# A change to a kernel

A Trainium2 kernel in raw Bass. Each change is traced through the code before it is run; then its result is given, and at the end why.

## The inputs

The reference program's inputs, by name, type and shape:

~~~text
x: float32 [8, 256, 128]
cond_8: float32 [8, 8]
L0_cond_W_base: float32 [128, 128]
L0_cond_b_base: float32 [128]
L0_cond_As: float32 [8, 16, 128]
L0_cond_Bs: float32 [8, 128, 16]
L0_ffn_ln1_w: float32 [128]
L0_ffn_ln1_b: float32 [128]
L0_ffn_ln2_w: float32 [128]
L0_ffn_ln2_b: float32 [128]
L0_ffn_smha_sim: float32 [128, 8]
L0_ffn_smha_gates: float32 [8]
L0_ffn_q_proj: float32 [8, 128, 128]
L0_ffn_k_proj: float32 [8, 128, 128]
L0_ffn_v_proj: float32 [8, 128, 128]
L0_ffn_o_proj: float32 [8, 128, 128]
L0_ffn_moe_sim: float32 [128, 8]
L0_ffn_moe_gates: float32 [8]
L0_ffn_w1: float32 [8, 128, 128]
L0_ffn_w2: float32 [8, 128, 128]
L1_cond_W_up: float32 [8, 256, 128]
L1_cond_b_up: float32 [8, 256]
L1_cond_W_gate: float32 [8, 256, 128]
L1_cond_b_gate: float32 [8, 256]
L1_cond_W_down: float32 [8, 128, 256]
L1_cond_b_down: float32 [8, 128]
L1_ffn_wg: float32 [128, 16]
L1_ffn_bg: float32 [16]
L1_ffn_w1: float32 [16, 128, 32]
L1_ffn_b1: float32 [16, 32]
L1_ffn_w2: float32 [16, 32, 128]
L1_ffn_b2: float32 [16, 128]
L1_ffn_gamma: float32 [128]
L1_ffn_beta: float32 [128]
L2_cond_skill_gate: float32 [8, 128, 512]
L2_cond_skill_up: float32 [8, 128, 512]
L2_cond_skill_down: float32 [8, 512, 128]
L2_cond_shared_gate: float32 [128, 512]
L2_cond_shared_up: float32 [128, 512]
L2_cond_shared_down: float32 [512, 128]
L2_ffn_phi_w: float32 [2048, 128]
L2_ffn_phi_b: float32 [2048]
L2_ffn_expert_w: float32 [64, 128, 128]
L2_ffn_expert_b: float32 [64, 128]
L3_cond_weight: float32 [8, 128, 128]
L3_cond_mask: float32 [128, 128]
L3_cond_bias: float32 [128]
L3_ffn_Wq: float32 [128, 128]
L3_ffn_Wk_c: float32 [128, 32]
L3_ffn_Wv_c: float32 [128, 32]
L3_ffn_Wk: float32 [32, 128]
L3_ffn_Wv: float32 [32, 128]
L3_ffn_Wo: float32 [128, 128]
L3_ffn_W_shared_in: float32 [128, 512]
L3_ffn_W_shared_out: float32 [256, 128]
L3_ffn_W1_shared: float32 [128, 512]
L3_ffn_W2_experts: float32 [8, 256, 128]
L3_ffn_Wg_gate: float32 [128, 2]
L3_ffn_We_gate: float32 [128, 8]
L3_ffn_group_bias: float32 [2]
L3_ffn_expert_bias: float32 [8]
L3_ffn_norm1_w: float32 [128]
L3_ffn_norm2_w: float32 [128]
~~~

## The kernel

This version passes the check below. Parts that the changes do not touch are left out, as marked.

~~~python
import numpy as np
import concourse.bass as bass
from concourse import mybir
from contextlib import ExitStack
F32 = mybir.dt.float32
BF16 = mybir.dt.bfloat16
U32 = mybir.dt.uint32
I32 = mybir.dt.int32
ALU = mybir.AluOpType
ACT = mybir.ActivationFunctionType
X = mybir.AxisListType.X
P = 128
T = 256
K = 2
NB = 8
U = 2
NI = NB // U
E = 8
EPS = 1e-5
RMS_EPS = 1e-6
NEG = -1e30
HEADS, DH = 16, 8
AVM = 64 + 8
STACK = 9 * DH
DC = 32
HALF = 1024
NSLOT = 64
PSLOT = 32
ST = 16
HEADW = 4 * P + NB + 4 + 4 * 8 + 2 * 16
SCALE0 = float(1.0 / np.sqrt(np.float32(P)))
SCALE3 = float(1.0 / np.sqrt(np.float32(DH)))
CONSTS = {}
def _constants():
    cols = []
    def put(name, a):
        a = np.asarray(a, np.float32)
        full = np.zeros((P, a.shape[1]), np.float32)
        full[:a.shape[0]] = a
        at = sum(c.shape[1] for c in cols)
        CONSTS[name] = (at, at + a.shape[1], a.shape[0])
        cols.append(full)
    k = np.arange(P)
    put("ident", np.eye(P))
    put("ones", np.ones((P, P)))
    put("causal", np.concatenate([np.where(k[None] <= k[:, None], 0, NEG), np.zeros((P, P)),
                                  np.where(k[None] <= k[:, None], 0, NEG)], 1))
    put("selR", (k[:, None] % 32 == 2 * (k[:, None] // 32) + np.arange(2 * P)[None] // P))
    put("samep", (k[:, None] % PSLOT == k[None] % PSLOT))
    pair = np.arange(0, DH, 2, dtype=np.float32) / np.float32(DH)
    inv = (np.float32(1.0) / np.float32(10000.0) ** pair).astype(np.float32)
    ang = np.arange(T, dtype=np.float32)[:, None] * inv[None]
    d = k % DH
    put("cos", np.cos(ang)[:, d // 2].T)
    put("sin", np.sin(ang)[:, d // 2].T * np.where(d % 2 == 0, -1, 1)[:, None])
    put("headg", (k[:, None] % 32 // DH == np.arange(4)[None]))
    c8 = np.arange(8 * P)[None]
    put("selM", (k[:, None] % 32 == 16 * (c8 // (4 * P)) + 4 * (c8 % (4 * P) // P) + c8 % P // 32))
    put("selD", (np.arange(64)[:, None] % 32 == np.arange(HALF)[None] // PSLOT))
    put("selP", (np.arange(64)[:, None] % PSLOT == k[None] % PSLOT))
    put("selG", ((k[:, None] % 32 < 8) & (k[:, None] % 4 == np.arange(4 * P)[None] // P)))
    put("ones3", np.ones((3, P)))
    put("later", np.tril(np.ones((3, 2)), -1))
    return np.concatenate(cols, 1)
_CONST_ARRAY = _constants()
NF32 = CONSTS["selM"][0]
NBF = CONSTS["ones3"][1] - NF32
ORDER_A = {
    "SP": """
# ... lines 70 to 79 left out
    UG0.5 SPR0.7 O1.6 UG1.5 QK.7 DN.5 NT1.6 SC.7 L1G.5 LOG1.6 VT.7 PT.7 MH0.6 AT.7 MH1.6 GTR1.6 SPR1.6 O1.7
    MOE.6 NT1.7 UG0.6 LOG1.7 MH0.7 UG1.6 MH1.7 GTR1.7 DN.6 SPR1.7 L1G.6 MOE.7 UG0.7 UG1.7 DN.7 L1G.7""",
    "ACT": """
    AF0.0 GX0.0 RX.0 GTR0.0 RW0.0 RW1.0 AF0.1 CV.0 QKC.0 EX.0 GX0.1 VC.0 PTC.0 GTR0.1 RW0.1 RW1.1 QKC.1 VC.1 AF1.0 AF0.2
    EX.1 PTC.1 GX1.0 GU0.0 GU1.0 GTR1.0 GX0.2 GTR0.2 AF1.1 SI0.0 RW0.2 RW1.2 SI1.0 GU0.1 AF0.3 GX1.1 GU1.1 DN.0
    QKC.2 GTR1.1 LX.0 GX0.3 EX.2 VC.2 PTC.2 GTR0.3 RW0.3 RW1.3 SI0.1 QKC.3 SI1.1 AF1.2 DN.1 EX.3 LX.1 AF0.4
    GX1.2 GU0.2 VC.3 PTC.3 GTR1.2 GU1.2 GX0.4 GTR0.4 AF1.3 SI0.2 RW0.4 RW1.4 SI1.2 GU0.3 DN.2 GU1.3 GX1.3 AF0.5
# ... lines 87 to 106 left out
ORDER_BD = {
# ... lines 108 to 209 left out
class Signals:
    def __init__(self, sem):
# ... lines 212 to 214 left out
        self.consts_loaded = sem("consts_loaded")
        self.spread_loaded = sem("spread_loaded")
        self.qk_loaded = sem("qk_loaded")
        self.cond_diff = sem("cond_diff")
        self.consts_bf = sem("consts_bf")
# ... lines 220 to 251 left out
        self.gate_ready = sem("gate_ready")
        self.gate_T = sem("gate_T")
        self.gateT_ready = sem("gateT_ready")
# ... lines 255 to 271 left out
        self.route_T = sem("route_T")
        self.mask_ready = sem("mask_ready")
        self.b_loaded = sem("b_loaded")
        self.phib_ready = sem("phib_ready")
        self.parts_stored = sem("parts_stored")
        self.parts_loaded = sem("parts_loaded")
        self.yr_ready = sem("yr_ready")
# ... lines 279 to 298 left out
        self.lg_mm = sem("lg_mm")
# ... lines 300 to 302 left out
        self.mdT_ready = sem("mdT_ready")
# ... lines 304 to 366 left out
def build(nc, A, out):
    with ExitStack() as ctx:
        def sb(name, shape, dt=F32):
            return ctx.enter_context(nc.sbuf_tensor(name, shape, dt))
        def per_stream(name, shape, dt=F32):
            return [sb(f"{name}{u}", shape, dt) for u in range(U)]
        PS = [ctx.enter_context(nc.psum_tensor(f"ps{u}", [P, 4, 512], F32)) for u in range(U)]
        PF = [PS[u][:, :, :].rearrange("p b c -> p (b c)") for u in range(U)]
        cst = sb("cst", [P, NF32])
        cbf = sb("cbf", [P, NBF], BF16)
        cpart = sb("cpart", [P, 2])
        condc = sb("condc", [P, NB, E])
        def con(name):
            a, b, rows = CONSTS[name]
            if a >= NF32:
                return cbf[0:rows, a - NF32:b - NF32]
            return cst[0:rows, a:b]
        ident, identb = con("ident"), sb("identb", [P, P], BF16)
        ones = con("ones")
        cos, sin = con("cos"), con("sin")
        arena_words = 35382
        arena = sb("arena", [P, arena_words])
        def region(first=0):
            at = [first]
            def take(shape, dt=F32):
                n = int(np.prod(shape[1:]))
                words = n if dt != BF16 else (n + 1) // 2
                v = arena[0:shape[0], at[0]:at[0] + words]
                at[0] += words
                assert at[0] <= arena_words, at[0]
                if dt != F32:
                    v = v.bitcast(dt)
                if len(shape) == 3:
                    v = v.rearrange("p (a b) -> p a b", a=shape[1])
                if len(shape) == 4:
                    v = v.rearrange("p (a b c) -> p a b c", a=shape[1], b=shape[2])
                return v
            return take
# ... lines 405 to 425 left out
        ta = region(NB * P + 2 * HALF + 8 * P + 4 + 2 * P + 2 + 12 * P)
# ... lines 427 to 429 left out
        def in_head(n):
            head_at[0] += n
            return head[:, head_at[0] - n:head_at[0]]
# ... lines 433 to 442 left out
        EXPW = 3 * T + 5
        wexp = [ta([P, EXPW]) for _ in range(U)]
        hsT = [yT[0][:, :, :], yT[1][:, :, :], ta([P, K, P])]
        def gate_pairs(shape):
            return [[ta(shape) for _ in range(U)] for _ in range(2)]
        nhT = [nT, [xC[u][:, :].rearrange("p (k d) -> p k d", k=K) for u in range(U)]]
        nrm, nsq = [nC, x1C], [sqC, y1C]
        gate_words = ta([P, NB * P])
        gate4 = [[gate_words[:, (2 * g + u) * T:(2 * g + u + 1) * T].rearrange("p (k c r) -> p k c r", k=K, c=4) for u in range(U)]
                 for g in range(2)]
        gateR = [ta([P, T]) for _ in range(2)]
        selR = con("selR").rearrange("k (h p) -> k h p", h=2)
        lnst, lnmv, lnva, lnrs = (gate_pairs(w) for w in ([P, K, 6], [P, K, 2], [P, K], [P, K]))
        gl_, gd, gs_, gm_ = (gate_pairs([P, K, E]) for _ in range(4))
        gss, grn, glow, gtop = (gate_pairs([P, K]) for _ in range(4))
# ... lines 458 to 462 left out
        cbf_f32 = both8m[:, 0:NBF]
# ... lines 464 to 472 left out
        tb = region()
        w3y = tb([P, NB, P])
        phiC = tb([P, 2 * HALF])
        l1w1, l1w2 = tb([P, 4, P]), tb([P, 4, P])
        l1b1 = tb([P, 4])
        l1b2 = tb([P, 2, P])
        l1g = tb([P, 2])
        shw = tb([P, 12, P])
        phib3 = tb([3, 2 * HALF], BF16)
        HID_AT = NB * P + 2 * HALF + 8 * P + 4 + 2 * P + 2 + 12 * P + HALF
        hid = [tb([P, 4, T]) for _ in range(NB)]
        skw = [tb([P, 2, 12, P]) for _ in range(U)]
# ... lines 485 to 489 left out
        phib_d = nc.dram_tensor("phib_scratch", (3, 2 * HALF), BF16).ap()
        nmd = tb([P, 16])
        nmd3 = [tb([P, P], BF16) for _ in range(2)]
        mdT = [tb([64, P], BF16) for _ in range(2)]
        dsum = tb([P, 32])
        nmc = tb([P, K, 4, 32])
        mcn = tb([P, K, 32])
# ... lines 497 to 499 left out
        rden = tb([P, K, 16])
        den_hi, den_lo, q_hi, q_lo, prod, rem = (H3[1][:, a, :].rearrange("p (k b e) -> p k b e", k=K, b=NB)
                                                 for a in range(6))
        rR, rRb = tb([P, T]), tb([P, T], BF16)
        rm8 = tb([P, 8])
        eD = [tb([P, K, HALF]) for _ in range(U)]
        td = region()
        csF = td([P, NB * P])
        td([P, 2 * HALF])
        ytl = td([P, ST, P])
# ... lines 510 to 535 left out
        EBB_AT = HID_AT + 10 * 2048 + 2048 + 2048 + 8 * P + 2 * P + 11 * ST + P
# ... lines 537 to 560 left out
        s = Signals(lambda name: ctx.enter_context(nc.semaphore(name)))
        out_stored = [s.out_stored0, s.out_stored1]
        second = [s.second0, s.second1]
        def at(b, n=1, k=0):
            return n * b + k + 1
        def loaded(b, dmas):
            return 16 * NI + 16 * dmas * (b // 2 + 1)
        def walk(order, step):
            for word in order.split():
                name, b = word.split(".")
                step(name, int(b))
        def nth(engine, steps, word):
            words = ORDER_A[engine].split()
            return sum(w.split(".")[0] in steps.split() for w in words[:words.index(word) + 1])
        w0_loads = [(w0[n], "L0_" + k) for n, k in (("q", "q_proj"), ("k", "k_proj"), ("v", "v_proj"), ("o", "o_proj"),
                                                    ("w1", "w1"), ("w2", "w2"))]
        FIRST = CONSTS["causal"][0]
        SPREAD = CONSTS["samep"][0]
        b_loads = [(l1w1, "l1w1"), (l1w2, "l1w2"), (l1b1, "l1b1"), (l1b2, "l1b2"), (l1g, "l1g"), (shw, "shared"),
                   (phiC, "phiC"), (phib, "phib"), (w3raw[:, :, :], "w3"), (mask3[:, :], "mask3")]
        c_loads = [(ebb, "expert_b")]
        d_loads = [(b3c, "bias3"), (wq, "Wq"), (wqs, "Wqs"), (wk, "Wk"),
# ... lines 583 to 587 left out
        def _(sp):
            sp.dma_start(head, A["head"]).then_inc(s.setup_loaded, 16)
            sp.dma_start(cst[:, 0:FIRST], A["consts_f"][:, 0:FIRST]).then_inc(s.setup_loaded, 16)
            for dst, src in w0_loads[:2]:
                sp.dma_start(dst, A[src]).then_inc(s.qk_loaded, 16)
            for dst in (cond, condc):
                sp.dma_start(dst[:, :, :], A["cond_bc"]).then_inc(s.spread_loaded, 16)
            sp.dma_start(cst[:, FIRST:SPREAD], A["consts_f"][:, FIRST:SPREAD]).then_inc(s.spread_loaded, 16)
            sp.dma_start(cbf_f32, A["consts_b"]).then_inc(s.consts_loaded, 16)
            sp.dma_start(cpart[:, :], A["consts_p"]).then_inc(s.consts_loaded, 16)
            for dst, src in w0_loads[2:]:
                sp.dma_start(dst, A[src]).then_inc(s.w0_loaded, 16)
            sp.dma_start(cst[:, SPREAD:], A["consts_f"][:, SPREAD:]).then_inc(s.b_loaded, 16)
            for dst, n in b_loads:
                sp.dma_start(dst, A[n]).then_inc(s.b_loaded, 16)
            sp.wait_ge(s.route_cond_ready, 1)
            def step_a(n, b):
                u = b % 2
                if n == "LE":
                    e = sp.value_load(idx[0:1, b, 0:1], min_val=0, max_val=E - 1)
                    if b >= 2:
                        sp.wait_ge(s.y1_ready, at(b - 2))
                    sp.dma_start(wexp[u], A["l1_experts"][e]).then_inc(second[u], 16)
            walk(ORDER_A["SP"], step_a)
            sp.wait_ge(s.a_done, 1)
            def step_b(n, b):
                u = b % 2
                if n == "LOAD":
                    chosen = [sp.value_load(idx[0:1, b, m:m + 1], min_val=0, max_val=E - 1) for m in range(2)]
                    if b >= 2:
                        sp.wait_ge(s.uC_mm, at(b - 2))
                    for m in range(2):
                        sp.dma_start(skw[u][:, m], A["skills"][chosen[m]]).then_inc(second[u], 16)
                if n in ("EWA", "EWB"):
                    h = ("EWA", "EWB").index(n)
                    sp.wait_ge(s.z_mm, at(4 * h + 3))
                    sp.dma_start(ew_c[h], A["expert_w"][h]).then_inc(s.ew_loaded, 16)
                if n == "EBD":
                    sp.wait_ge(s.xt_added, 4 * NB)
                    sp.wait_ge(s.mcT_ready, NB)
                    sp.wait_ge(s.selp_loaded, 16)
                    for dst, n in c_loads:
                        sp.dma_start(dst, A[n]).then_inc(s.c_loaded, 16)
                    for dst, n in d_loads:
                        sp.dma_start(dst, A[n]).then_inc(s.d_loaded, 16)
            def step_d(n, b):
                u = b % 2
                if n == "ST":
                    sp.wait_ge(s.out_ready, at(b))
                    sp.dma_start(out[b], xC[u][:, :]).then_inc(out_stored[u], 16)
            def step_bd(n, b):
                step_b(n, b)
                step_d(n, b)
            walk(ORDER_BD["SP"], step_bd)
            for u in range(2):
                sp.wait_ge(out_stored[u], 16 * NI)
            sp.sem_inc(s.stores_left, 1)
        @block.tensor
        def _(pe):
# ... lines 647 to 655 left out
            def step_a(n, b):
# ... lines 657 to 672 left out
                for g in range(2):
# ... lines 674 to 679 left out
                    if n == f"LOG{g}":
                        if b == 0:
                            pe.wait_ge(s.weff_ready, 2)
                        pe.wait_ge(s.nC_ready, nth("ACT", "AF0 AF1", f"AF{g}.{b}"))
                        for k in range(K):
                            mm(bank[:, k * 16:k * 16 + E], nrm[g][u][:, k * P:(k + 1) * P], sims[g], start=True, stop=True)
                        pe.wait_ge(s.sq_ready, nth("ACT", "AF0 AF1", f"AF{g}.{b}"))
                        for k in range(K):
                            last = mm(bank[:, k * 16 + E:k * 16 + E + 1], nsq[g][u][:, k * P:(k + 1) * P], ones[:, 0:1],
                                      start=True, stop=True)
                        last.then_inc(s.logit_mm, 1)
                    if n == f"GTR{g}":
                        pe.wait_ge(s.gate_ready, nth("DVE", "GE0 GE1", f"GE{g}.{b}"))
                        for k in range(K):
                            last = tr(bank[:, T + k * P:T + (k + 1) * P], gate4[g][u][:, k].rearrange("p c r -> p (c r)"), ident)
                        last.then_inc(s.gate_T, 1)
                    if n == f"SPR{g}":
                        pe.wait_ge(s.gateT_ready, nth("ACT", "GTR0 GTR1", f"GTR{g}.{b}"))
                        if g == 0 and b == 0:
                            pe.wait_ge(s.spread_loaded, 16 * 3)
                            pe.wait_ge(s.weff_ready, 3)
                        if g == 0 and b >= 2:
                            pe.wait_ge(s.hid_scaled, at(b - 2, 2, 1))
# ... lines 703 to 708 left out
                        last.then_inc(s.gate_bc, 1)
                if n == "QK":
                    if b == 0:
                        pe.wait_ge(s.qk_loaded, 32)
                    else:
                        pe.wait_ge(s.attn_scaled, at(b - 1, 2, 1))
                    for j, w in enumerate(("q", "k")):
# ... lines 716 to 799 left out
                    last.then_inc(s.l1_logit_mm, 1)
            walk(ORDER_A["PE"], step_a)
            pe.wait_ge(s.b_loaded, all_b)
            pe.wait_ge(s.consts_bf, 1)
            pe.wait_ge(s.a_done, 1)
            for b in range(NB):
                if b == 3:
# ... lines 807 to 814 left out
                        last = mm(PS[1][:, (2 * b + h) % 4, j * T:(j + 1) * T], l1w1[:, 2 * h + j, :], uR[:, b, :],
                                  start=True, stop=True)
                    last.then_inc(s.l1_hid_mm, 1)
            selM = con("selM").rearrange("k (a j p) -> k a j p", a=2, j=4)
            selD = con("selD")
            low, high = PS[0], PS[1]
            def step_b(n, b):
                u = b % 2
                pair = slice(32 * (b // 2), 32 * (b // 2) + 32)
                for h in range(2):
                    if n == f"BC{h}":
                        if h == 0:
                            if b == 0:
                                pe.wait_ge(s.mask_ready, 1)
                            else:
                                pe.wait_ge(s.zn_aff, at(b - 1))
                        else:
                            pe.wait_ge(s.l1_hid_ready, at(b, 2, 0))
                        for j in range(2):
                            last = mm(low[:, 1, j * T:(j + 1) * T], selM[pair, b % 2, 2 * h + j, :], rRb[pair, :], start=True, stop=True)
                        last.then_inc(s.l1_bc_mm, 1)
                if n == "Z":
                    pe.wait_ge(s.l1_hid_ready, at(b, 2, 1))
                    if b > 0:
                        pe.wait_ge(s.zn_ready, at(b - 1))
                    for k in range(K):
                        o = low[:, 0, k * P:(k + 1) * P]
                        for j in range(4):
                            mm(o, hid[b][:, j, k * P:(k + 1) * P], l1w2[:, j, :], start=j == 0, stop=False)
                        mm(o, rR[pair, k * P:(k + 1) * P], l1b2[pair, b % 2, :], start=False, stop=False)
                        last = mm(o, uR[:, b, k * P:(k + 1) * P], ident, start=False, stop=True)
                    last.then_inc(s.z_mm, 1)
                if n == "ZT":
# ... lines 848 to 886 left out
                for st_ in range(8):
                    h, k, c = st_ // 4, st_ // 2 % 2, st_ % 2
                    if n == f"LG{st_}":
                        if st_ < 2:
                            pe.wait_ge(s.uC_ready, at(b))
                            if b == 0:
                                pe.wait_ge(s.parts_loaded, 16)
                            else:
                                pe.wait_ge(s.eD_ready, at(b - 1, 8, 6 + c))
                        else:
                            pe.wait_ge(s.eD_ready, at(b, 8, st_ - 2))
                        col = h * HALF + c * 512
                        mm(high[:, c, :], uR[:, b, k * P:(k + 1) * P], phiC[:, col:col + 512], start=True, stop=False)
                        mm(high[:, c, :], con("ones3"), phib3[:, col:col + 512], start=False, stop=True).then_inc(s.lg_mm, 1)
                    if n == f"MT{st_}":
                        pe.wait_ge(s.md_ready, at(b, 8, st_))
                        if st_ > 0:
                            pe.wait_ge(s.mdT_ready, at(b, 8, st_ - 1))
                        elif b > 0:
                            pe.wait_ge(s.mcT_ready, at(b - 1))
                        tr(high[:, 3, P + 64 * c:P + 64 * (c + 1)].bitcast(BF16), nmd3[c], identb[:, :]).then_inc(s.md_T, 1)
                    if n == f"SH{st_}":
                        pe.wait_ge(s.mdT_ready, at(b, 8, st_))
                        pe.wait_ge(s.lg_read, at(b, 8, st_))
                        mm(high[:, c, :], mdT[c], selD[:, 0:512], start=False, stop=True,
# ... lines 912 to 1140 left out
            def step_bd(n, b):
                step_b(n, b)
                step_d(n, b)
            walk(ORDER_BD["PE"], step_bd)
        @block.scalar
        def _(act):
# ... lines 1147 to 1156 left out
            def step_a(n, b):
                u = b % 2
                for g in range(2):
# ... lines 1160 to 1172 left out
                    if n == f"GX{g}":
                        act.wait_ge(s.gdiff, nth("DVE", "GB0 GB1", f"GB{g}.{b}"))
                        av(gd[g][u], gd[g][u], ACT.Exp).then_inc(s.gexp, 1)
                    if n == f"GTR{g}":
                        act.wait_ge(s.gate_T, nth("PE", "GTR0 GTR1", f"GTR{g}.{b}"))
                        if b > 0:
                            act.wait_ge(s.gate_bc, nth("PE", "SPR0 SPR1", f"SPR{g}.{b - 1}"))
                        av(gateR[g], bank[:, T:2 * T], ACT.Copy).then_inc(s.gateT_ready, 1)
                for h in range(2):
                    if n == f"RW{h}":
                        act.wait_ge(s.gate_bc, nth("PE", "SPR0 SPR1", f"SPR0.{b}"))
                        if b >= 2:
                            act.wait_ge(s.attn_scaled, at(b - 2, 2, 1))
                        av(rwB[u][:, 4 * h:4 * h + 4, :].rearrange("p e t -> p (e t)"),
                           wide[:, 2 * h:2 * h + 2, :].rearrange("p c t -> p (c t)"), ACT.Copy).then_inc(s.gateB_ready, 1)
                    if n == f"GU{h}":
                        act.wait_ge(s.moe_hid, at(b, 2, h))
# ... lines 1190 to 1194 left out
                    act.wait_ge(s.cond_diff, 1)
                    av(cond[:, :, :], cond[:, :, :], ACT.Exp)
                    av(wsel[:, :, :], wsel[:, :, :], ACT.Exp).then_inc(s.sig_exp, 1)
                if n == "CV":
                    act.wait_ge(s.consts_loaded, 32)
                    av(cbf[:, :], cbf_f32, ACT.Copy)
                    av(identb[:, :], ident, ACT.Copy).then_inc(s.consts_bf, 1)
                if n == "QKC":
                    act.wait_ge(s.qk_mm, at(b))
                    if b >= 2:
                        act.wait_ge(s.score_mm, at(b - 2))
                    av(qkC[u].rearrange("p a t -> p (a t)"), mid, ACT.Copy).then_inc(s.qk_ready, 1)
                if n == "VC":
                    act.wait_ge(s.v_mm, at(b))
                    if b >= 2:
                        act.wait_ge(s.attn_mm, at(b - 2))
                    av(vT[u].rearrange("p k d -> p (k d)"), tail[:, 0:T], ACT.Copy).then_inc(s.v_ready, 1)
                if n == "EX":
                    act.wait_ge(s.mx_ready, at(b))
# ... lines 1214 to 1216 left out
                if n == "PTC":
                    act.wait_ge(s.prob_T, at(b))
                    if b >= 2:
                        act.wait_ge(s.attn_mm, at(b - 2))
                    av(attT[u], mid[:, 0:3 * P], ACT.Copy).then_inc(s.probT_ready, 1)
                for j in range(2):
                    if n == f"SI{j}":
# ... lines 1224 to 1243 left out
            def step_b(n, b):
                u = b % 2
                if n == "ZT":
                    act.wait_ge(s.zn_T, at(b))
                    if b >= 2:
                        act.wait_ge(s.x2_ready, at(b - 2))
                    av(sqC[u][:, :], low[:, 1, 0:T], ACT.Identity, scale=l1g[:, 0:1],
                       bias=l1g[:, 1:2]).then_inc(s.zn_aff, 1)
                for q in range(6):
                    if n == f"SG{q}":
                        act.wait_ge(s.sk_gate, at(b, 6, q))
                        if q == 0 and b >= 2:
                            act.wait_ge(s.uC_mm, at(b - 2))
                        av(H3[u][:, 2 * q:2 * q + 2, :].rearrange("p a t -> p (a t)"), low[:, 2, :],
                           ACT.Gelu_apprx_tanh).then_inc(s.sk_gelu, 1)
                if n == "UC":
                    act.wait_ge(s.uC_mm, at(b))
                    av(uR[:, b, :], low[:, 2, 0:T], ACT.Copy).then_inc(s.uC_ready, 1)
                if n == "UT":
                    act.wait_ge(s.uC_T, at(b))
                    if b >= 2:
                        act.wait_ge(s.xt_mm, at(b - 2, 4, 3))
                    av(uT[u].rearrange("p k d -> p (k d)"), low[:, 3, 0:T], ACT.Copy).then_inc(s.uT_ready, 1)
                for st_ in range(8):
                    h, k, c = st_ // 4, st_ // 2 % 2, st_ % 2
                    if n == f"MT{st_}":
                        act.wait_ge(s.md_T, at(b, 8, st_))
                        av(mdT[c], high[0:64, 3, P + 64 * c:P + 64 * (c + 1)].bitcast(BF16), ACT.Copy).then_inc(s.mdT_ready, 1)
                    if n == f"SH{st_}":
                        act.wait_ge(s.lg_shift, at(b, 8, st_))
                        if k == 0 and c == 0 and b > 0:
                            act.wait_ge(s.xt_mm, at(b - 1, 4, 2 * h + 1))
                        av(eD[h][:, k, c * 512:(c + 1) * 512], high[:, c, :], ACT.Exp).then_inc(s.eD_ready, 1)
                if n == "MC":
                    act.wait_ge(s.mc_T, at(b))
                    av(mcR[0:64, b, :], high[0:64, 3, 0:P].bitcast(BF16), ACT.Copy).then_inc(s.mcT_ready, 1)
                for h in range(2):
                    if n == f"JT{h}":
                        act.wait_ge(s.yn_ready, h + 1)
                        act.wait_ge(s.uC_mm, NB)
                        for t in range(8 * h, 8 * h + 8):
                            last = av(xn[:, t, :], xacc[:, t, :], ACT.Tanh, scale=rstd16[:, t:t + 1], bias=nb16[:, t:t + 1])
                        last.then_inc(s.xn_ready, 1)
                    if n == f"JN{h}":
                        act.wait_ge(s.xn_T, h + 1)
                        av(xnC[:, h * 1024:(h + 1) * 1024], PF[0][:, 1024:2048], ACT.Copy).then_inc(s.xn_copied, 1)
            low, scores = PS[0], PS[1]
            def step_d(n, b):
# ... lines 1292 to 1358 left out
            def step_bd(n, b):
                step_b(n, b)
                step_d(n, b)
            walk(ORDER_BD["ACT"], step_bd)
        @block.vector
        def _(dve):
            V = nc.vector
# ... lines 1366 to 1401 left out
            def step_a(n, b):
# ... lines 1403 to 1442 left out
                for g in range(2):
# ... lines 1444 to 1478 left out
                    if n == f"GB{g}":
# ... lines 1480 to 1491 left out
                        V.scalar_tensor_tensor(D, L, 0.0, top0.unsqueeze(2).to_broadcast(full), ALU.max,
                                               ALU.subtract).then_inc(s.gdiff, 1)
                        for k in range(K):
                            V.match_replace(S[:, k, :], m8[:, k, :], L[:, k, :], 9.0)
                        dr()
                        V.tensor_tensor(L, L, low0.unsqueeze(2).to_broadcast(full), ALU.is_gt)
                        dr()
                        V.scalar_tensor_tensor(S, S, 0.0, L, ALU.is_gt, ALU.mult)
                    if n == f"GE{g}":
                        D, S, den1 = gd[g][u], gs_[g][u], glow[g][u]
                        dr()
                        dve.wait_ge(s.gexp, nth("ACT", "GX0 GX1", f"GX{g}.{b}"))
                        if b >= 2:
                            dve.wait_ge(s.gate_T, nth("PE", "GTR0 GTR1", f"GTR{g}.{b - 2}"))
                        V.tensor_tensor(D, D, S, ALU.mult)
                        dr()
                        V.reduce_sum(den1, D, X)
                        dr()
                        V.reciprocal(den1, den1)
                        dr()
                        four = [P, K, 4, E]
                        V.tensor_tensor(gate4[g][u][:, :, :, 0:E], D.unsqueeze(2).to_broadcast(four),
                                        den1.unsqueeze(2).unsqueeze(3).to_broadcast(four), ALU.mult).then_inc(s.gate_ready, 1)
                for h in range(2):
                    half = slice(4 * h, 4 * h + 4)
                    if n == f"S8A{h}":
# ... lines 1518 to 1532 left out
                if n == "MXA":
                    dve.wait_ge(s.score_mm, at(b))
                    if b == 0:
                        dve.wait_ge(s.spread_loaded, 48)
                    if b >= 2:
                        dve.wait_ge(s.prob_T, at(b - 2))
# ... lines 1539 to 1615 left out
                dr()
            V.tensor_scalar(rR, rR, 0.0, None, ALU.is_lt)
            dr()
            V.tensor_copy(rRb, rR)
            dr().then_inc(s.mask_ready, 1)
            low, high = PS[0], PS[1]
            def step_b(n, b):
                u = b % 2
# ... lines 1624 to 1859 left out
            def step_bd(n, b):
                step_b(n, b)
                step_d(n, b)
            walk(ORDER_BD["DVE"], step_bd)
        @block.gpsimd
        def _(pool):
            G = nc.gpsimd
# ... lines 1867 to 1869 left out
            def step_a(n, b):
# ... lines 1871 to 1880 left out
                if n == "PH":
                    pool.wait_ge(s.b_loaded, all_b)
                    for j in range(3):
                        G.tensor_copy(phib_parts[:, j, :], phib)
                        pool.drain()
                        if j < 2:
                            G.tensor_tensor(phib, phib, phib_parts[:, j, :], ALU.subtract)
                            pool.drain()
                    pool.dma_start(phib_d.rearrange("j (p q) -> p j q", q=16), phib_parts[:, :, :]).then_inc(s.parts_stored, 16)
                if n == "PX":
                    pool.wait_ge(s.consts_bf, 1)
                    G.tensor_copy(selPx[0:64], con("selP").unsqueeze(1).to_broadcast([64, ST, P]))
                    pool.drain()
                    G.memset(mcR[64:67, :, :], 1.0)
                    pool.drain()
            walk(ORDER_A["POOL"], step_a)
            pool.wait_ge(s.a_done, 1)
            for c in range(2):
                G.memset(nmd3[c], 0.0)
            G.memset(mc3, 0.0)
            G.memset(xacc[:, :, :], 0.0)
            pool.drain().then_inc(s.phib_ready, 1)
            pool.wait_ge(s.parts_stored, 16)
            pool.dma_start(phib3, phib_d).then_inc(s.parts_loaded, 16)
            pool.dma_start(selPx[64:67].rearrange("k a p -> k (a p)"), phib_d).then_inc(s.selp_loaded, 16)
            def step_b(n, b):
                u = b % 2
                if n == "RSZ":
                    pool.wait_ge(s.zn_stats, 2 * NB + at(b))
                    G.tensor_scalar(varz[u], mv[u][:, :, 1], EPS, None, ALU.add)
                    pool.drain()
                    G.tensor_tensor(rstd[u][:, :], varz[u], half_neg, ALU.pow).then_inc(s.zn_rstd, 1)
                for h in range(2):
                    half = slice(8 * h, 8 * h + 8)
                    if n == f"JR{h}":
                        pool.wait_ge(s.xn_pre, h + 1)
                        G.tensor_scalar(var16[:, half], mv16[:, half, 1], EPS, None, ALU.add)
                        pool.drain()
                        G.tensor_tensor(rstd16[:, half], var16[:, half], neg16, ALU.pow).then_inc(s.yr_ready, 1)
                batches = [P, NB, P]
                if n == "W":
                    if b == 0:
                        pool.wait_ge(s.spread_loaded, 48)
                        G.tensor_tensor(w3raw[:, :, :], w3raw[:, :, :], mask3[:, :].unsqueeze(1).to_broadcast([P, E, P]), ALU.mult)
                    pool.drain()
                    y = condc[:, :, b:b + 1].to_broadcast(batches)
                    w = w3raw[:, b:b + 1, :].to_broadcast(batches)
                    G.tensor_tensor(wb3[:, :, :] if b == 0 else w3y[:, :, :], w, y, ALU.mult)
                if n == "WA" and b > 0:
                    pool.drain()
                    G.tensor_tensor(wb3[:, :, :], wb3[:, :, :], w3y[:, :, :], ALU.add)
                if n == "VZ":
                    pool.wait_ge(s.xt_added, 4 * NB)
                    G.memset(nmp, 0.0)
                    for c in range(2):
                        G.memset(V3[c], 0.0)
                    pool.drain()
                    for c in range(2):
                        G.memset(V3[c][:, :, :, DH:DH + 1], 1.0)
                    pool.drain().then_inc(s.wb3_ready, 1)
# ... lines 1941 to 1970 left out
            def step_bd(n, b):
                step_b(n, b)
                step_d(n, b)
            walk(ORDER_BD["POOL"], step_bd)
def _lay(a, *shape):
    return np.ascontiguousarray(a.reshape(*shape))
def kernel(**kw):
# ... lines 1978 to 1983 left out
    l1, l2, l3 = "L1_ffn_", "L2_cond_", "L3_ffn_"
# ... lines 1985 to 1993 left out
    shared = np.concatenate([cols4(v[l2 + "shared_gate"]), cols4(v[l2 + "shared_up"]),
                             v[l2 + "shared_down"].reshape(4, P, P).transpose(1, 0, 2)], 1)
    swap = np.arange(P) ^ 1
    ew = v["L2_ffn_expert_w"].transpose(1, 0, 2).reshape(P, 2, 32 * P).transpose(1, 0, 2)
    eb = np.repeat(v["L2_ffn_expert_b"].reshape(ST, 4, P).transpose(1, 0, 2), PSLOT, axis=0)
    phi = v["L2_ffn_phi_w"].T
    pairs = np.zeros((4, 2, 16, 2, P), np.float32)
    for a in range(2):
        pairs[:, a, :, a, :] = v[l1 + "b2"]
    pairs = pairs.reshape(P, 2, P)
    ca = _CONST_ARRAY
    A_np = {
        "x": v["x"].transpose(0, 2, 1),
# ... lines 2007 to 2016 left out
        "l1_experts": experts, "skills": skills, "shared": shared,
        "l1w1": v[l1 + "w1"].transpose(1, 0, 2).reshape(P, 4, P),
        "l1w2": v[l1 + "w2"].reshape(4, P, P).transpose(1, 0, 2),
        "l1b1": v[l1 + "b1"].reshape(4, P).T, "l1b2": pairs,
        "l1g": np.stack([v[l1 + "gamma"], v[l1 + "beta"]], 1),
        "phiC": phi, "phib": v["L2_ffn_phi_b"].reshape(P, 16),
        "expert_w": ew, "expert_b": eb,
# ... lines 2024 to 2036 left out
    A = {n: nc.dram_tensor("in_" + n, a.shape, F32, kind="ExternalInput").ap() for n, a in A_np.items()}
    out = nc.dram_tensor("out", (NB, P, T), F32, kind="ExternalOutput").ap()
# ... lines 2039 to 2042 left out
~~~

## The check

Each version is built for the chip and then run in the instruction-level simulator with its race detector on. The run must end, and the outputs must be finite and agree with the reference within bounds. A version can fail by a data race, a semaphore race, a deadlock, NaN or inf, wrong values, a read of memory that it has not written, or a refusal by the build. The simulator fills memory that was never written with NaN and refuses most reads of bytes that still belong to an earlier tile. The race detector takes semaphore waits and drains, with what follows from them, as order. Queue order serves between TensorE's matmuls and transposes, except in the row-tile case below; on another engine it does not order a compute instruction's write after an earlier compute instruction's read, whatever the distance. It also counts as data races, when nothing orders them, two engines on one PSUM bank and 32-partition quadrant, reads included; two matmuls from different row tiles of one tiling mode into one bank and quadrant; and two Pool instructions in which different Q7 cores both read or both write the same 16 partitions, the cores being counted from each operand's start partition. A wait on an engine's compute instruction covers its earlier compute instructions. Most reads of SBUF or PSUM bytes last written under another tensor's name are refused, padding included.

## Change 1, to the kernel above

~~~diff
--- before.py
+++ after.py
@@ -45,7 +45,6 @@
     put("ones", np.ones((P, P)))
     put("causal", np.concatenate([np.where(k[None] <= k[:, None], 0, NEG), np.zeros((P, P)),
                                   np.where(k[None] <= k[:, None], 0, NEG)], 1))
-    put("selR", (k[:, None] % 32 == 2 * (k[:, None] // 32) + np.arange(2 * P)[None] // P))
     put("samep", (k[:, None] % PSLOT == k[None] % PSLOT))
     pair = np.arange(0, DH, 2, dtype=np.float32) / np.float32(DH)
     inv = (np.float32(1.0) / np.float32(10000.0) ** pair).astype(np.float32)
@@ -54,8 +53,10 @@
     put("cos", np.cos(ang)[:, d // 2].T)
     put("sin", np.sin(ang)[:, d // 2].T * np.where(d % 2 == 0, -1, 1)[:, None])
     put("headg", (k[:, None] % 32 // DH == np.arange(4)[None]))
-    c8 = np.arange(8 * P)[None]
-    put("selM", (k[:, None] % 32 == 16 * (c8 // (4 * P)) + 4 * (c8 % (4 * P) // P) + c8 % P // 32))
+    put("rowb", (k[:, None] // 16 == np.arange(NB)[None]))
+    c4 = np.arange(4 * P)[None]
+    put("selR", (k[:, None] % 32 < 3 * E) & (k[:, None] % E == 2 * (k[:, None] // 32) + np.arange(2 * P)[None] // P))
+    put("selM", (k[:, None] % 16 == 4 * (c4 // P) + c4 % P // 32))
     put("selD", (np.arange(64)[:, None] % 32 == np.arange(HALF)[None] // PSLOT))
     put("selP", (np.arange(64)[:, None] % PSLOT == k[None] % PSLOT))
     put("selG", ((k[:, None] % 32 < 8) & (k[:, None] % 4 == np.arange(4 * P)[None] // P)))
@@ -63,7 +64,7 @@
     put("later", np.tril(np.ones((3, 2)), -1))
     return np.concatenate(cols, 1)
 _CONST_ARRAY = _constants()
-NF32 = CONSTS["selM"][0]
+NF32 = CONSTS["selR"][0]
 NBF = CONSTS["ones3"][1] - NF32
 ORDER_A = {
     "SP": """
@@ -80,7 +81,7 @@
     UG0.5 SPR0.7 O1.6 UG1.5 QK.7 DN.5 NT1.6 SC.7 L1G.5 LOG1.6 VT.7 PT.7 MH0.6 AT.7 MH1.6 GTR1.6 SPR1.6 O1.7
     MOE.6 NT1.7 UG0.6 LOG1.7 MH0.7 UG1.6 MH1.7 GTR1.7 DN.6 SPR1.7 L1G.6 MOE.7 UG0.7 UG1.7 DN.7 L1G.7""",
     "ACT": """
-    AF0.0 GX0.0 RX.0 GTR0.0 RW0.0 RW1.0 AF0.1 CV.0 QKC.0 EX.0 GX0.1 VC.0 PTC.0 GTR0.1 RW0.1 RW1.1 QKC.1 VC.1 AF1.0 AF0.2
+    AF0.0 GX0.0 RX.0 CV.0 GTR0.0 RW0.0 RW1.0 AF0.1 QKC.0 EX.0 GX0.1 VC.0 PTC.0 GTR0.1 RW0.1 RW1.1 QKC.1 VC.1 AF1.0 AF0.2
     EX.1 PTC.1 GX1.0 GU0.0 GU1.0 GTR1.0 GX0.2 GTR0.2 AF1.1 SI0.0 RW0.2 RW1.2 SI1.0 GU0.1 AF0.3 GX1.1 GU1.1 DN.0
     QKC.2 GTR1.1 LX.0 GX0.3 EX.2 VC.2 PTC.2 GTR0.3 RW0.3 RW1.3 SI0.1 QKC.3 SI1.1 AF1.2 DN.1 EX.3 LX.1 AF0.4
     GX1.2 GU0.2 VC.3 PTC.3 GTR1.2 GU1.2 GX0.4 GTR0.4 AF1.3 SI0.2 RW0.4 RW1.4 SI1.2 GU0.3 DN.2 GU1.3 GX1.3 AF0.5
@@ -272,6 +273,7 @@
         self.route_T = sem("route_T")
         self.mask_ready = sem("mask_ready")
         self.b_loaded = sem("b_loaded")
+        self.l1b2_loaded = sem("l1b2_loaded")
         self.phib_ready = sem("phib_ready")
         self.parts_stored = sem("parts_stored")
         self.parts_loaded = sem("parts_loaded")
@@ -381,10 +383,13 @@
             if a >= NF32:
                 return cbf[0:rows, a - NF32:b - NF32]
             return cst[0:rows, a:b]
+        def con_all_rows(name):
+            a, b, _ = CONSTS[name]
+            return cbf[:, a - NF32:b - NF32]
         ident, identb = con("ident"), sb("identb", [P, P], BF16)
         ones = con("ones")
         cos, sin = con("cos"), con("sin")
-        arena_words = 35382
+        arena_words = 35396
         arena = sb("arena", [P, arena_words])
         def region(first=0):
             at = [first]
@@ -447,10 +452,10 @@
             return [[ta(shape) for _ in range(U)] for _ in range(2)]
         nhT = [nT, [xC[u][:, :].rearrange("p (k d) -> p k d", k=K) for u in range(U)]]
         nrm, nsq = [nC, x1C], [sqC, y1C]
-        gate_words = ta([P, NB * P])
-        gate4 = [[gate_words[:, (2 * g + u) * T:(2 * g + u + 1) * T].rearrange("p (k c r) -> p k c r", k=K, c=4) for u in range(U)]
+        gate_words = ta([P, 4 * P])
+        gate4 = [[gate_words[:, (2 * g + u) * P:(2 * g + u + 1) * P].bitcast(BF16).rearrange("p (k c r) -> p k c r", k=K, c=4) for u in range(U)]
                  for g in range(2)]
-        gateR = [ta([P, T]) for _ in range(2)]
+        gateR = [ta([P, T], BF16) for _ in range(2)]
         selR = con("selR").rearrange("k (h p) -> k h p", h=2)
         lnst, lnmv, lnva, lnrs = (gate_pairs(w) for w in ([P, K, 6], [P, K, 2], [P, K], [P, K]))
         gl_, gd, gs_, gm_ = (gate_pairs([P, K, E]) for _ in range(4))
@@ -475,10 +480,10 @@
         phiC = tb([P, 2 * HALF])
         l1w1, l1w2 = tb([P, 4, P]), tb([P, 4, P])
         l1b1 = tb([P, 4])
-        l1b2 = tb([P, 2, P])
+        tb([P, 2 * P])
         l1g = tb([P, 2])
         shw = tb([P, 12, P])
-        phib3 = tb([3, 2 * HALF], BF16)
+        phib3 = tb([P, 2 * HALF], BF16)
         HID_AT = NB * P + 2 * HALF + 8 * P + 4 + 2 * P + 2 + 12 * P + HALF
         hid = [tb([P, 4, T]) for _ in range(NB)]
         skw = [tb([P, 2, 12, P]) for _ in range(U)]
@@ -490,7 +495,7 @@
         phib_d = nc.dram_tensor("phib_scratch", (3, 2 * HALF), BF16).ap()
         nmd = tb([P, 16])
         nmd3 = [tb([P, P], BF16) for _ in range(2)]
-        mdT = [tb([64, P], BF16) for _ in range(2)]
+        mdT = [tb([P, P], BF16) for _ in range(2)]
         dsum = tb([P, 32])
         nmc = tb([P, K, 4, 32])
         mcn = tb([P, K, 32])
@@ -500,9 +505,10 @@
         rden = tb([P, K, 16])
         den_hi, den_lo, q_hi, q_lo, prod, rem = (H3[1][:, a, :].rearrange("p (k b e) -> p k b e", k=K, b=NB)
                                                  for a in range(6))
-        rR, rRb = tb([P, T]), tb([P, T], BF16)
+        rR, rRb = tb([P, T]), tb([P, NB, T], BF16)
         rm8 = tb([P, 8])
         eD = [tb([P, K, HALF]) for _ in range(U)]
+        l1b2 = tb([P, NB, P])
         td = region()
         csF = td([P, NB * P])
         td([P, 2 * HALF])
@@ -576,7 +582,7 @@
                                                     ("w1", "w1"), ("w2", "w2"))]
         FIRST = CONSTS["causal"][0]
         SPREAD = CONSTS["samep"][0]
-        b_loads = [(l1w1, "l1w1"), (l1w2, "l1w2"), (l1b1, "l1b1"), (l1b2, "l1b2"), (l1g, "l1g"), (shw, "shared"),
+        b_loads = [(l1w1, "l1w1"), (l1w2, "l1w2"), (l1b1, "l1b1"), (l1g, "l1g"), (shw, "shared"),
                    (phiC, "phiC"), (phib, "phib"), (w3raw[:, :, :], "w3"), (mask3[:, :], "mask3")]
         c_loads = [(ebb, "expert_b")]
         d_loads = [(b3c, "bias3"), (wq, "Wq"), (wqs, "Wqs"), (wk, "Wk"),
@@ -610,6 +616,7 @@
                     sp.dma_start(wexp[u], A["l1_experts"][e]).then_inc(second[u], 16)
             walk(ORDER_A["SP"], step_a)
             sp.wait_ge(s.a_done, 1)
+            sp.dma_start(l1b2, A["l1b2"]).then_inc(s.l1b2_loaded, 16)
             def step_b(n, b):
                 u = b % 2
                 if n == "LOAD":
@@ -691,12 +698,13 @@
                     if n == f"GTR{g}":
                         pe.wait_ge(s.gate_ready, nth("DVE", "GE0 GE1", f"GE{g}.{b}"))
                         for k in range(K):
-                            last = tr(bank[:, T + k * P:T + (k + 1) * P], gate4[g][u][:, k].rearrange("p c r -> p (c r)"), ident)
+                            last = tr(bank[:, T:T + P].bitcast(BF16)[:, k * P:(k + 1) * P],
+                                      gate4[g][u][:, k].rearrange("p c r -> p (c r)"), identb[:, :])
                         last.then_inc(s.gate_T, 1)
                     if n == f"SPR{g}":
                         pe.wait_ge(s.gateT_ready, nth("ACT", "GTR0 GTR1", f"GTR{g}.{b}"))
                         if g == 0 and b == 0:
-                            pe.wait_ge(s.spread_loaded, 16 * 3)
+                            pe.wait_ge(s.consts_bf, 16 // 16)
                             pe.wait_ge(s.weff_ready, 3)
                         if g == 0 and b >= 2:
                             pe.wait_ge(s.hid_scaled, at(b - 2, 2, 1))
@@ -815,33 +823,34 @@
                         last = mm(PS[1][:, (2 * b + h) % 4, j * T:(j + 1) * T], l1w1[:, 2 * h + j, :], uR[:, b, :],
                                   start=True, stop=True)
                     last.then_inc(s.l1_hid_mm, 1)
-            selM = con("selM").rearrange("k (a j p) -> k a j p", a=2, j=4)
-            selD = con("selD")
+            selM = con("selM").rearrange("k (j p) -> k j p", j=4)
+            selD = con_all_rows("selD")
+            ones_rows = con_all_rows("ones3")
             low, high = PS[0], PS[1]
             def step_b(n, b):
                 u = b % 2
-                pair = slice(32 * (b // 2), 32 * (b // 2) + 32)
                 for h in range(2):
                     if n == f"BC{h}":
                         if h == 0:
-                            if b == 0:
-                                pe.wait_ge(s.mask_ready, 1)
-                            else:
+                            pe.wait_ge(s.mask_ready, at(b))
+                            if b > 0:
                                 pe.wait_ge(s.zn_aff, at(b - 1))
                         else:
                             pe.wait_ge(s.l1_hid_ready, at(b, 2, 0))
                         for j in range(2):
-                            last = mm(low[:, 1, j * T:(j + 1) * T], selM[pair, b % 2, 2 * h + j, :], rRb[pair, :], start=True, stop=True)
+                            last = mm(low[:, 1, j * T:(j + 1) * T], selM[:, 2 * h + j, :], rRb[:, b, :], start=True, stop=True)
                         last.then_inc(s.l1_bc_mm, 1)
                 if n == "Z":
                     pe.wait_ge(s.l1_hid_ready, at(b, 2, 1))
                     if b > 0:
                         pe.wait_ge(s.zn_ready, at(b - 1))
+                    else:
+                        pe.wait_ge(s.l1b2_loaded, 16)
                     for k in range(K):
                         o = low[:, 0, k * P:(k + 1) * P]
                         for j in range(4):
                             mm(o, hid[b][:, j, k * P:(k + 1) * P], l1w2[:, j, :], start=j == 0, stop=False)
-                        mm(o, rR[pair, k * P:(k + 1) * P], l1b2[pair, b % 2, :], start=False, stop=False)
+                        mm(o, rR[:, k * P:(k + 1) * P], l1b2[:, b, :], start=False, stop=False)
                         last = mm(o, uR[:, b, k * P:(k + 1) * P], ident, start=False, stop=True)
                     last.then_inc(s.z_mm, 1)
                 if n == "ZT":
@@ -897,7 +906,7 @@
                             pe.wait_ge(s.eD_ready, at(b, 8, st_ - 2))
                         col = h * HALF + c * 512
                         mm(high[:, c, :], uR[:, b, k * P:(k + 1) * P], phiC[:, col:col + 512], start=True, stop=False)
-                        mm(high[:, c, :], con("ones3"), phib3[:, col:col + 512], start=False, stop=True).then_inc(s.lg_mm, 1)
+                        mm(high[:, c, :], ones_rows, phib3[:, col:col + 512], start=False, stop=True).then_inc(s.lg_mm, 1)
                     if n == f"MT{st_}":
                         pe.wait_ge(s.md_ready, at(b, 8, st_))
                         if st_ > 0:
@@ -1177,7 +1186,7 @@
                         act.wait_ge(s.gate_T, nth("PE", "GTR0 GTR1", f"GTR{g}.{b}"))
                         if b > 0:
                             act.wait_ge(s.gate_bc, nth("PE", "SPR0 SPR1", f"SPR{g}.{b - 1}"))
-                        av(gateR[g], bank[:, T:2 * T], ACT.Copy).then_inc(s.gateT_ready, 1)
+                        av(gateR[g], bank[:, T:T + P].bitcast(BF16), ACT.Copy).then_inc(s.gateT_ready, 1)
                 for h in range(2):
                     if n == f"RW{h}":
                         act.wait_ge(s.gate_bc, nth("PE", "SPR0 SPR1", f"SPR0.{b}"))
@@ -1268,7 +1277,7 @@
                     h, k, c = st_ // 4, st_ // 2 % 2, st_ % 2
                     if n == f"MT{st_}":
                         act.wait_ge(s.md_T, at(b, 8, st_))
-                        av(mdT[c], high[0:64, 3, P + 64 * c:P + 64 * (c + 1)].bitcast(BF16), ACT.Copy).then_inc(s.mdT_ready, 1)
+                        av(mdT[c], high[:, 3, P + 64 * c:P + 64 * (c + 1)].bitcast(BF16), ACT.Copy).then_inc(s.mdT_ready, 1)
                     if n == f"SH{st_}":
                         act.wait_ge(s.lg_shift, at(b, 8, st_))
                         if k == 0 and c == 0 and b > 0:
@@ -1498,7 +1507,7 @@
                         dr()
                         V.scalar_tensor_tensor(S, S, 0.0, L, ALU.is_gt, ALU.mult)
                     if n == f"GE{g}":
-                        D, S, den1 = gd[g][u], gs_[g][u], glow[g][u]
+                        D, S, den1, parts = gd[g][u], gs_[g][u], glow[g][u], gate4[g][u]
                         dr()
                         dve.wait_ge(s.gexp, nth("ACT", "GX0 GX1", f"GX{g}.{b}"))
                         if b >= 2:
@@ -1510,8 +1519,16 @@
                         V.reciprocal(den1, den1)
                         dr()
                         four = [P, K, 4, E]
-                        V.tensor_tensor(gate4[g][u][:, :, :, 0:E], D.unsqueeze(2).to_broadcast(four),
-                                        den1.unsqueeze(2).unsqueeze(3).to_broadcast(four), ALU.mult).then_inc(s.gate_ready, 1)
+                        V.tensor_tensor(D, D, den1.unsqueeze(2).to_broadcast([P, K, E]), ALU.mult)
+                        dr()
+                        V.tensor_copy(parts[:, :, :, 0:E], D.unsqueeze(2).to_broadcast(four))
+                        dr()
+                        V.tensor_tensor(D, D, parts[:, :, 0, 0:E], ALU.subtract)
+                        dr()
+                        V.tensor_copy(parts[:, :, :, E:2 * E], D.unsqueeze(2).to_broadcast(four))
+                        dr()
+                        V.tensor_tensor(parts[:, :, :, 2 * E:3 * E], D.unsqueeze(2).to_broadcast(four),
+                                        parts[:, :, :, E:2 * E], ALU.subtract).then_inc(s.gate_ready, 1)
                 for h in range(2):
                     half = slice(4 * h, 4 * h + 4)
                     if n == f"S8A{h}":
@@ -1616,8 +1633,9 @@
                 dr()
             V.tensor_scalar(rR, rR, 0.0, None, ALU.is_lt)
             dr()
-            V.tensor_copy(rRb, rR)
-            dr().then_inc(s.mask_ready, 1)
+            for b in range(NB):
+                V.tensor_scalar(rRb[:, b, :], rR, con("rowb")[:, b:b + 1], None, ALU.mult).then_inc(s.mask_ready, 1)
+            dr()
             low, high = PS[0], PS[1]
             def step_b(n, b):
                 u = b % 2
@@ -1895,13 +1913,14 @@
                     pool.drain()
             walk(ORDER_A["POOL"], step_a)
             pool.wait_ge(s.a_done, 1)
+            G.memset(phib3, 0.0)
             for c in range(2):
                 G.memset(nmd3[c], 0.0)
             G.memset(mc3, 0.0)
             G.memset(xacc[:, :, :], 0.0)
             pool.drain().then_inc(s.phib_ready, 1)
             pool.wait_ge(s.parts_stored, 16)
-            pool.dma_start(phib3, phib_d).then_inc(s.parts_loaded, 16)
+            pool.dma_start(phib3[0:3, :], phib_d).then_inc(s.parts_loaded, 16)
             pool.dma_start(selPx[64:67].rearrange("k a p -> k (a p)"), phib_d).then_inc(s.selp_loaded, 16)
             def step_b(n, b):
                 u = b % 2
@@ -1997,10 +2016,10 @@
     ew = v["L2_ffn_expert_w"].transpose(1, 0, 2).reshape(P, 2, 32 * P).transpose(1, 0, 2)
     eb = np.repeat(v["L2_ffn_expert_b"].reshape(ST, 4, P).transpose(1, 0, 2), PSLOT, axis=0)
     phi = v["L2_ffn_phi_w"].T
-    pairs = np.zeros((4, 2, 16, 2, P), np.float32)
-    for a in range(2):
-        pairs[:, a, :, a, :] = v[l1 + "b2"]
-    pairs = pairs.reshape(P, 2, P)
+    own_rows = np.zeros((NB, 16, NB, P), np.float32)
+    for b in range(NB):
+        own_rows[b, :, b, :] = v[l1 + "b2"]
+    own_rows = own_rows.reshape(P, NB, P)
     ca = _CONST_ARRAY
     A_np = {
         "x": v["x"].transpose(0, 2, 1),
@@ -2017,7 +2036,7 @@
         "l1_experts": experts, "skills": skills, "shared": shared,
         "l1w1": v[l1 + "w1"].transpose(1, 0, 2).reshape(P, 4, P),
         "l1w2": v[l1 + "w2"].reshape(4, P, P).transpose(1, 0, 2),
-        "l1b1": v[l1 + "b1"].reshape(4, P).T, "l1b2": pairs,
+        "l1b1": v[l1 + "b1"].reshape(4, P).T, "l1b2": own_rows,
         "l1g": np.stack([v[l1 + "gamma"], v[l1 + "beta"]], 1),
         "phiC": phi, "phib": v["L2_ffn_phi_b"].reshape(P, 16),
         "expert_w": ew, "expert_b": eb,
~~~

### Trace

1. The diff, in order.
 - Constants: `selR` leaves the fp32 part; `rowb` (8 columns), a new `selR` and a 512-column `selM` enter; `NF32` moves to `selR`.
 - ACT order: `CV.0` moves from after `AF0.1` to between `RX.0` and `GTR0.0`.
 - A semaphore `l1b2_loaded`, a helper `con_all_rows`, and 14 more arena words.
 - `gate4` and `gateR` become BF16, with `gate_words` at 512 words.
 - `l1b2`, `phib3`, `mdT` and `rRb` change shape or place; the `l1b2` load leaves `b_loads` and follows `a_done` on SP.
 - PE `GTR` uses `identb` and a BF16 bank view; `SPR` waits on `consts_bf` in place of `spread_loaded`.
 - PE `BC`, `Z` and `LG` contract over all 128 rows; ACT `GTR` and `MT` views change.
 - DVE `GE` writes three parts; `mask_ready` counts to 8; Pool clears `phib3`; the host array for `l1b2` is rebuilt.

2. Constants. Old `selR` picked `k % 32 == 2*(k//32)+h`, a value below 8. New `selR` needs `k % 32 < 24` and `k % 8` equal to that value, so it adds three rows r, r+8 and r+16. For k=41, k//32=1, k%32=9 and k%8=1, while h=0 wants 2, so it is not chosen; k=42 is. That fits three parts of one gate. `selM` has row condition `k % 16 == 4*j + q`. With `rRb[:, b, :]` holding only rows 16b to 16b+15, b=0 uses rows 0-15, b=3 rows 48-63 and b=7 rows 112-127. The old pair form gave the same rows. Values agree.

3. Gate storage. Four buffers of 128 words make 512 words, and each holds 256 BF16 = 2*4*32. `GE` writes r from 0 to 23. Are r=24..31 clean? The old version also left r=8..31 unwritten here and transposed all of them, so a clear of these columns must lie in omitted lines; how that clear is written cannot be seen.

4. The three parts on DVE. D is normalized, copied to part 0, then `V.tensor_tensor(D, D, parts[:, :, 0, 0:E], ALU.subtract)` forms the remainder, with part 1 and part 2 following. A `dr()` stands between each dependent pair. The last one carries `gate_ready`, which covers the earlier writes. The `gate_T` wait at b-2 still precedes the first write to that u. The subtraction of a rounded value is benign in fp32, and three BF16 parts keep nearly all of its bits.

5. Transpose operands. Input, identity and output are all BF16; the Trainium skill's PSUM page says a transpose writes the input dtype uncast. Output runs are 128 elements at word-aligned starts, so every pair fills an aligned word. `bank[:, T:T+P]` holds 256 BF16 and `gateR` 256. Legal.

6. Who writes `identb` before PE `GTR0.0` reads it? The writer is ACT in `CV`: `av(identb[:, :], ident, ACT.Copy).then_inc(s.consts_bf, 1)`. The reader's printed wait is only `pe.wait_ge(s.gate_ready, nth("DVE", "GE0 GE1", f"GE{g}.{b}"))`. For g=0, b=0, the DVE step waits `gexp` for `GX0.0`. ACT's order is `AF0.0 GX0.0 RX.0 CV.0 GTR0.0`, so `GX0.0` is ahead of `CV.0`, and a `gexp` count covers only what precedes it. `gate_ready` therefore does not cover `CV`.

7. Can `SPR0.0`'s new `pe.wait_ge(s.consts_bf, 16 // 16)` cover it? The value is 1, which is right for `selR`. ACT `GTR0.0` waits for PE `GTR0.0`, and `SPR0.0` waits for ACT's `gateT_ready`, so PE reaches that wait only after its transpose. It comes too late for `identb`.

8. Could an omitted PE or DVE line carry the order instead? In the previous ACT order, `GTR0.0` came before `CV.0`, and it waits for `gate_T` from PE `GTR0.0`. Had any old line made PE's `GTR0.0` depend on `consts_bf`, directly or through DVE, ACT would have waited for PE and PE for a later ACT step: a deadlock, yet that version passed. So no unchanged omitted line supplies this order. The changed lines add `consts_bf` only in `SPR`. ACT's position of `CV.0` ahead of its own `GTR0.0` orders ACT, not PE's read. The write and read of `identb` are unordered.

9. Which comes first in time? After `GX0.0`, ACT must do `RX.0`, the `consts_loaded` wait, and a copy of NBF = 256+512+1024+128+512+128+2 = 2562 columns. At 0.833 ns each that is about 2.1 µs, before the `identb` copy. DVE has small operations of at most 64 elements per partition. The PE read can fall before the write, in which case the bytes are the NaN fill; either way the pair is unordered.

10. `l1b2`, `phib3`, `mdT`. `l1b2` is loaded after `a_done` and PE waits 16 at `Z.0`; later trips follow. `phib3` is cleared by Pool, a drain follows, then the DMA writes rows 0-2 and raises `parts_loaded`, waited at `LG0.0`. Rows 3-127 meet zero rows of `ones3`. `mdT` gets all 128 rows of the transpose, and `selD` rows from 64 are zero. `Z` sums `rR` against host rows that are nonzero only for block b. These close. Whether the shifted tail of `tb` meets a `td` buffer lies in omitted lines.

11. `mask_ready`. Eight `tensor_scalar` writes each add 1; PE `BC0.b` waits `at(b)` = b+1, so 1, 4 and 8 for b = 0, 3 and 7. Each wait covers that b's slice. The load of `rowb` is in `cst[:, SPREAD:]` under `b_loaded`; what orders DVE's read after it lies at least partly in omitted lines.

12. Weighing. The `identb` read in PE `GTR0.0` has no ordering with ACT's write, on any schedule, and step 8 rules out a hidden one. A NaN from a too-early read is the possible second face of the same fault. The forecast is a reported data race between ACT and PE on `identb`.

Verdict before the run: it fails with a data race (chance of passing: 4 in 100).

### Result

The version read memory that it had not written, or went out of bounds.

~~~text
RuntimeError: Attempt to read data for sbuf tensor identb (id: 10) accessed memory that's uninitialized
~~~

## Trying a fix

Step 6 found this fault: the uninitialized `identb` (id 10) of the message is what PE `GTR0.0` reads before ACT `CV.0` writes it, the timing of step 9. The repair supplies a `consts_bf` wait ahead of that transpose; `SPR0.0` waits too late.

~~~diff
--- before.py
+++ after.py
@@ -698,4 +698,6 @@
                     if n == f"GTR{g}":
                         pe.wait_ge(s.gate_ready, nth("DVE", "GE0 GE1", f"GE{g}.{b}"))
+                        if g == 0 and b == 0:
+                            pe.wait_ge(s.consts_bf, 1)
                         for k in range(K):
                             last = tr(bank[:, T:T + P].bitcast(BF16)[:, k * P:(k + 1) * P],
~~~

The increment of `consts_bf` sits on the `identb` copy, so the wait orders the write before `GTR0.0` and later transposes. `CV.0` precedes ACT's `GTR0.0`, and its printed wait is on a load without a printed gate, so a deadlock is unlikely. The residual risk is the shifted tail of `tb`: `rRb` and `l1b2` add 1920 words, and the regions that overlap them lie in omitted lines. A pass is likely. Chance of passing: 80 in 100.

The patched version passed the check.

The run confirms the cure: `GTR0.0` now waits for the count that the `identb` copy raises, a real order, though the patched version was not run on a chip. PE's transpose and the steps behind it now also come after the 2560-column `cbf` copy, which ACT makes before the `identb` copy. The pass also answers the doubt about the tail of `tb` within this check only.

## Why change 1 failed

The deciding rules are the check's ban on unwritten reads and the Trainium skill's overview: engines synchronise only through semaphores. Before the change this transpose took `ident`, which lies in `cst` and needs no ACT copy, and the printed `identb` reader, `MT`, came after PE's `pe.wait_ge(s.consts_bf, 1)`. A chip would transpose with stale bytes whenever PE arrived first.

The trace in hindsight. Steps 6 to 8 reach the cause, and step 8's deadlock argument holds. The forecast went wrong in step 12.

Step 9 is right that at an early read "the bytes are the NaN fill", but it stops there. The check lists "a read of memory that it has not written" as a failure in its own right, and most such reads, this one of `identb` included, are refused before any NaN spreads. Step 12 then calls NaN "the possible second face" and never weighs the unwritten read.

Step 9's own figures, about 2.1 µs of ACT work besides `RX.0` and a load wait against DVE operations of at most 64 elements, favoured PE arriving first as far as the printed lines go; the starts of the DVE and PE orders are left out. Whether the detector would report the pair on a schedule where ACT wins was not run. Step 9's column sum of 2562 is wrong: `NBF` stops at the end of `ones3`, so the 2 columns of `later` are not in it and the sum is 2560; the time stays about 2.1 µs.

The trace named no second independent fault, and the patched version, with the one added wait, met none in the check.

To carry over. When an operand is switched to a buffer that another engine fills later, find an order from that fill to the first new reader, by a direct wait or through a chain of waits. If it is missing, the change is wrong whichever engine arrives first; where the buffer has never been written, this check refuses most early reads as unwritten memory.
